# A change to a kernel

A Trainium2 kernel in raw Bass. Each change is traced through the code before it is run; then its result is given, and at the end why.

## The inputs

The reference program's inputs, by name, type and shape:

~~~text
x: float32 [12500, 128]
src: int32 [212500]
dst: int32 [212500]
edge_type_16: int32 [212500]
L0_gnn_weight: float32 [8, 128, 128]
L0_gnn_w_comp: float32 [16, 8]
L0_gnn_h_bias: float32 [128]
L1_gnn_W_neigh: float32 [128, 128]
L1_gnn_W_self: float32 [128, 128]
L1_gnn_b_self: float32 [128]
~~~

## The kernel

This version passes the check below. Parts that the changes do not touch are left out, as marked.

~~~python
import concourse.bass as bass
from concourse import mybir
from contextlib import ExitStack
import math
F32 = mybir.dt.float32
I32 = mybir.dt.int32
ALU = mybir.AluOpType
ACT = mybir.ActivationFunctionType
AX = mybir.AxisListType.X
BF16 = mybir.dt.bfloat16
DVE_ONLY = [mybir.EngineType.DVE]
P = 128
WIN = 16
SPAN = 21
CPG = 8
UNROLL = 8
SLOTS = 8
AHEAD = 6
WIDE_SLOTS = 4
TPH = 4
QUAD = TPH * P
# ... lines 22 to 27 stand in the diff
REACH = 64
MERGE = 2
FAR = 65536.0
EPS = 1e-5
def gnn_kernel(nc, x_in, src, dst, etype, weight, w_comp, h_bias, w_neigh, w_self, b_self, x1_rows, out):
# ... lines 33 to 40 left out
    etiles = -(-n_edges // (P * P))
    chunks = etiles * P
    groups = chunks // CPG
# ... lines 44 to 54 left out
    full_rows = ntiles * P
    nbodies = tiles_p // UNROLL
    assert nodes_p >= n_nodes + SPAN and rest_nodes > 0 and tiles_p == TPH * bodies
    last_quad = n_nodes // QUAD
    last_tiles = ntiles - last_quad * TPH
    HALF = UNROLL // 2
    DUOS = CPG // 2
    pairs = groups // 2
    assert full_ntiles == last_quad * TPH + 1
    def done_at(k):
        return groups if k == last_quad else (17 * (k + 1) + 3) // 2
    def front(g):
        return 0 if g < PLAIN else min(FRONT, max(2 * g - 2 - 2 * BEHIND, 0) // 17)
# ... lines 68 to 80 stand in the diff
        first_col.append(first_col[-1] + -(-room[-1] // MERGE) * MERGE)
    late_cols = first_col[-1]
    late_groups = -(-late_cols // CPG)
    widest = max(room)
    def piece(q, h):
        g0 = unit_at[q]
        before = sum(late_of(g) for g in range(g0, g0 + h))
        after = before + late_of(g0 + h)
# ... lines 89 to 99 left out
        spans_at.append(sum(1 for c, n in spans if c < j * CPG))
    ctx = ExitStack()
    with ctx:
        def sb(name, shape, dt=F32):
            return ctx.enter_context(nc.sbuf_tensor(name, shape, dt))
        def pb(name, shape):
            return ctx.enter_context(nc.psum_tensor(name, shape, F32))
        def sem(name):
            return ctx.enter_context(nc.semaphore(name))
# ... lines 109 to 113 left out
        rows = sb("rows", [P, SLOTS, CPG, d])
# ... lines 115 to 117 left out
        src_t = sb("src_t", [P, chunks + SLOTS * CPG], I32)
        rel_t = sb("rel_t", [P, chunks])
        base = sb("base", [1, chunks // 2], I32)
# ... lines 121 to 131 left out
        count_i = sb("count_i", [P, etiles + groups], I32)
        count_v = sb("count_v", [P, etiles + groups], I32)
        thr = sb("thr", [P, etiles + groups])
# ... lines 135 to 137 left out
        lates8 = sb("lates8", [P, etiles])
        verdict = sb("verdict", [P, 8])
        steps = sb("steps", [P, etiles * P])
        part_f = sb("part_f", [P, 2])
        loops_b = sb("loops_b", [P, chunks], BF16)
# ... lines 143 to 148 stand in the diff
        idx_l = picked_mem[:, 0:picked_cols].bitcast(I32)
        rel_l = picked_mem[:, picked_cols:2 * picked_cols]
        wb = picked_mem[:, 0:n_bases * d].rearrange("p (b o) -> p b o", b=n_bases)
        base_l = sb("base_l", [1, len(spans)], I32)
# ... lines 153 to 226 left out
        parts_i = second_layer(TPH * unit_cols).rearrange("p (v c) -> p v c", v=TPH).bitcast(I32)
# ... lines 228 to 234 left out
        picked_later = rdeg[:, 0, 0:etiles]
        apart = halves[:, 0:chunks].rearrange("p (t e) -> p t e", t=etiles)
        scratch = sums[:, 0:chunks]
# ... lines 238 to 296 left out
        w1 = Sweep("_o1")
# ... lines 298 to 311 left out
        s_dl = sem("s_dl")
# ... lines 313 to 317 left out
        s_trc = sem("s_trc")
        s_rowp = sem("s_rowp")
# ... lines 320 to 325 stand in the diff
        s_based = sem("s_based")
        s_order = sem("s_order")
# ... lines 328 to 334 left out
        with nc.Block(no_gpsimd_drain=True) as block:
# ... lines 336 to 362 left out
            def _(pool):
                nc.gpsimd.iota(lane_i[:, :], pattern=[[1, P]], base=0, channel_multiplier=0).then_inc(s_const, 1)
                nc.gpsimd.iota(part_i[:, :], pattern=[[0, 1]], base=0, channel_multiplier=1).then_inc(s_const, 1)
                nc.gpsimd.iota(count_i[:, 0:etiles], pattern=[[P, etiles]], base=0, channel_multiplier=1).then_inc(s_const, 1)
# ... lines 367 to 373 left out
                nc.gpsimd.memset(src_t[:, chunks:chunks + SLOTS * CPG], 0).then_inc(s_const, 1)
                pool.wait_ge(w1.idx_ready, 1)
                for s in range(AHEAD):
                    for c in range(CPG):
                        pool.indirect_dma_start(
                            out=rows[:, s, c, :], out_offset=None, in_=x_in,
                            in_offset=bass.IndirectOffsetOnAxis(ap=idx[:, s, c:c + 1], axis=0)).then_inc(first_in[s], 16)
            @block.scalar
            def _(act):
# ... lines 383 to 395 left out
                for k, (q, m) in enumerate(quads):
                    act.wait_ge(s_tr, k + 1)
                    nc.scalar.copy(src_t[:, q * P:(q + m) * P], tps[0][:, 0:m, :]).then_inc(s_trc, 1)
# ... lines 399 to 404 left out
            def _(dve):
# ... lines 406 to 421 left out
                nc.vector.tensor_scalar(padding[:, :], count_i[:, 0:etiles], float(full_chunks), None,
                                        ALU.is_ge).then_inc(s_dl, 1)
# ... lines 424 to 429 left out
                nc.vector.tensor_scalar(first_of_duo, even_lane, part_f[:, 0:1], None, ALU.is_equal)
                nc.vector.tensor_scalar(next_chunk, lanes[:, :], 1.0, part_f[:, 0:1], ALU.add, ALU.is_equal)
                nc.vector.tensor_scalar(next_tile, lanes[:, :], 1.0 - P, part_f[:, 0:1], ALU.add, ALU.is_equal)
                nc.vector.tensor_scalar(tri_f[:, :], lanes[:, :], part_f[:, 0:1], None, ALU.is_ge).then_inc(s_dl, 1)
# ... lines 434 to 441 stand in the diff
                dve.wait_ge(s_dl, 10)
                nc.vector.tensor_scalar(count_v[:, :], count_v[:, :], 16, None, ALU.arith_shift_right).then_inc(s_dl, 1)
                dve.wait_ge(s_dl, 11)
                nc.vector.tensor_scalar(thr[:, :], count_v[:, :], float(FRONT), float(QUAD), ALU.min,
                                        ALU.mult).then_inc(s_dl, 1)
                dve.wait_ge(s_dl, 12)
# ... lines 448 to 453 stand in the diff
                nc.vector.tensor_reduce(lo, dst_i, AX, ALU.min).then_inc(s_dl, 1)
                dve.wait_ge(s_dl, 15)
                nc.vector.tensor_scalar(lo, lo, float(n_nodes), None, ALU.min).then_inc(s_lo, 1)
                nc.vector.tensor_scalar(work1, dst_i, float(n_nodes), None, ALU.min).then_inc(s_dl, 1)
# ... lines 458 to 462 left out
                nc.vector.tensor_tensor(work2, work1, duo_lo[:, :].unsqueeze(2).to_broadcast([P, etiles, P]),
                                        ALU.subtract).then_inc(s_relf, 1)
                dve.wait_ge(s_srcf, 1)
                nc.vector.tensor_tensor(apart, work0, thr[:, 0:etiles].unsqueeze(2).to_broadcast([P, etiles, P]),
                                        ALU.is_ge).then_inc(s_dl, 1)
                nc.vector.scalar_tensor_tensor(out=xt[:, 0, :], in0=work1[:, etiles - 1, :], scalar=float(n_nodes),
                                               in1=work1[:, etiles - 1, :], op0=ALU.is_lt, op1=ALU.mult).then_inc(s_dl, 1)
                nc.vector.tensor_reduce(hi[:, 0:etiles - 1], work1[:, 0:etiles - 1, :], AX, ALU.max).then_inc(s_dl, 1)
                nc.vector.tensor_tensor(flat[:, :, 0:P - 1], work1[:, :, 1:P], work1[:, :, 0:P - 1],
                                        ALU.subtract).then_inc(s_order, 1)
                dve.wait_ge(s_next, 1)
                nc.vector.tensor_tensor(flat[:, :, P - 1], next_lo, work1[:, :, P - 1], ALU.subtract).then_inc(s_order, 1)
                dve.wait_ge(s_dl, 19)
                nc.vector.tensor_reduce(lates[:, :], apart, AX, ALU.add).then_inc(s_dl, 1)
                nc.vector.tensor_reduce(hi[:, etiles - 1:etiles], xt[:, 0, :], AX, ALU.max).then_inc(s_dl, 1)
                dve.wait_ge(s_order, 2)
# ... lines 479 to 484 stand in the diff
                                               op0=ALU.mult, op1=ALU.add).then_inc(s_dl, 1)
                dve.wait_ge(s_dl, 22)
                nc.vector.scalar_tensor_tensor(out=lates[:, :], in0=padding[:, :], scalar=20.0, in1=lates[:, :],
                                               op0=ALU.mult, op1=ALU.add).then_inc(s_dl, 1)
                dve.wait_ge(s_dl, 23)
                nc.vector.tensor_tensor(lates[:, :], lates[:, :], expected[:, :], ALU.subtract).then_inc(s_tot, 1)
                dve.wait_ge(s_tot, 1)
                nc.vector.tensor_tensor(lates[:, :], lates[:, :], picked_later, ALU.mult).then_inc(s_tot, 1)
                dve.wait_ge(s_tot, 2)
                nc.vector.tensor_tensor(apart, work0, work1, ALU.not_equal).then_inc(s_dl, 1)
                nc.vector.tensor_tensor(expected[:, :], hi, due[:, :], ALU.subtract).then_inc(s_dl, 1)
                nc.vector.tensor_tensor(due[:, :], due[:, :], duo_lo[:, :], ALU.subtract).then_inc(s_dl, 1)
                nc.vector.tensor_tensor(padding[:, :], hi, duo_lo[:, :], ALU.subtract).then_inc(s_dl, 1)
                dve.wait_ge(s_dl, 27)
                nc.vector.tensor_reduce(orders[:, 0:1], steps[:, :], AX, ALU.max).then_inc(s_dl, 1)
                nc.vector.tensor_reduce(orders[:, 1:2], due[:, :], AX, ALU.max).then_inc(s_dl, 1)
                nc.vector.tensor_reduce(verdict[:, 3:4], expected[:, :], AX, ALU.max).then_inc(s_dl, 1)
                nc.vector.tensor_reduce(wide, padding[:, :], AX, ALU.max).then_inc(s_lo, 1)
                nc.vector.tensor_tensor(apart, apart, flat, ALU.mult).then_inc(s_order, 1)
                nc.vector.tensor_reduce(orders[:, 3:4], steps[:, :], AX, ALU.min).then_inc(s_order, 1)
                dve.wait_ge(s_order, 6)
                nc.vector.tensor_reduce(orders[:, 4:5], apart.rearrange("p t e -> p (t e)"), AX, ALU.max).then_inc(s_order, 1)
                dve.wait_ge(s_dl, 30)
                nc.vector.tensor_scalar(orders[:, 0:1], orders[:, 0:1], -1.0, None, ALU.add).then_inc(s_order, 1)
                nc.vector.tensor_scalar(orders[:, 3:4], orders[:, 3:4], -1.0, None, ALU.mult).then_inc(s_order, 1)
# ... lines 510 to 513 left out
                nc.vector.tensor_reduce(late[:, 0:1], orders[:, :], AX, ALU.max).then_inc(s_dl, 1)
                dve.wait_ge(s_dl, 32)
                nc.vector.tensor_tensor(late[0:1, 0:1], late[0:1, 0:1], lo[0:1, 0:1], ALU.max).then_inc(s_order, 1)
                for k, (q, m) in enumerate(quads):
                    dve.wait_ge(s_trr, k + 1)
                    nc.vector.tensor_copy(rel_t[:, q * P:(q + m) * P].rearrange("p (t e) -> p t e", t=m),
                                          tps[1][:, 0:m, :]).then_inc(s_relc, 1)
                dve.wait_ge(s_chk, 1)
                seen = scratch[0:etiles, 2 * P:6 * P].rearrange("p (k e) -> p k e", k=TPH)
# ... lines 523 to 534 stand in the diff
                nc.vector.tensor_reduce(verdict[0:etiles, 5:6], seen[:, 0, :], AX, ALU.min).then_inc(s_dl, 1)
                dve.wait_ge(s_dl, 38)
                for i, s in enumerate(range(9, 17)):
                    n = P - s
                    last = nc.vector.tensor_tensor(wide_by[:, i, 0:n], seen[:, 3, s:s + n], seen[:, 2, 0:n],
                                                   ALU.subtract)
                    if i:
# ... lines 542 to 548 stand in the diff
                    n = P - s
                    if i:
                        last = nc.vector.scalar_tensor_tensor(out=wide_by[:, i, 0:n], in0=wide_by[:, i, 0:n],
                                                              scalar=float(1 - MERGE * (REACH + P)), in1=short_of[:, i, 0:n],
# ... lines 553 to 558 left out
                nc.vector.tensor_reduce(verdict[0:etiles, 7:8], wide_by.rearrange("p s c -> p (s c)"), AX,
                                        ALU.max).then_inc(s_dl, 1)
                nc.vector.tensor_scalar(verdict[0:etiles, 4:5], verdict[0:etiles, 4:5], -float(DRIFT), None,
# ... lines 562 to 568 stand in the diff
                                        ALU.add).then_inc(s_dl, 1)
                dve.wait_ge(s_dl, 47)
                nc.vector.tensor_reduce(late[0:etiles, 1:2], verdict[0:etiles, 3:8], AX, ALU.max).then_inc(s_dl, 1)
# ... lines 572 to 576 left out
                nc.vector.tensor_reduce(flags[0:1, 0:2], lbank[0][0:1, 0:2, :], AX, ALU.max).then_inc(s_dl, 1)
                dve.wait_ge(s_dl, 49)
                nc.vector.tensor_copy(span[0:1, 0:1], flags[0:1, 0:1]).then_inc(s_dl, 1)
                nc.vector.tensor_scalar(flags[0:1, 2:3], flags[0:1, 0:1], float(SPAN), None, ALU.is_lt).then_inc(s_dl, 1)
                dve.wait_ge(s_dl, 51)
                nc.vector.scalar_tensor_tensor(out=span[0:1, 1:2], in0=flags[0:1, 1:2], scalar=0.0,
                                               in1=flags[0:1, 2:3], op0=ALU.is_le, op1=ALU.mult).then_inc(s_dl, 1)
# ... lines 584 to 627 left out
        def gather_groups(pool, w, table, first=0):
            def body(i, us):
                for u in us:
# ... lines 631 to 636 left out
                    for c in range(real):
                        pool.indirect_dma_start(
                            out=rows[:, s, c, :], out_offset=None, in_=table,
                            in_offset=bass.IndirectOffsetOnAxis(ap=idx[:, s, c:c + 1], axis=0)
# ... lines 641 to 678 left out
        def load_relations_by_body(sp, w):
# ... lines 680 to 686 left out
            def last_half():
                e0 = full_chunks * P
                part = last_group_chunks * n_rels
# ... lines 690 to 838 left out
        def tile_factors(dve, n, k):
# ... lines 840 to 843 left out
            nc.vector.scalar_tensor_tensor(out=shift[:, :], in0=mv[:, :, 0], scalar=-1.0, in1=rstd[:, :],
                                           op0=ALU.mult, op1=ALU.mult).then_inc(n.factors, 1)
# ... lines 846 to 856 left out
        def store_last_rows(sp, n, table):
            sp.wait_ge(n.norm, last_quad + 2)
            sp.dma_start(table[last_quad * QUAD:full_ntiles * P, :], xout[:, 0, 0, :]).then_inc(n.stored_late, 16)
            sp.dma_start(table[full_ntiles * P:n_nodes, :], xout[0:rest_nodes, 0, 1, :]).then_inc(n.stored_late, 16)
        w2 = Sweep("_o2")
        n1, n2 = Norm("_o1"), Norm("_o2")
        with nc.If(in_order):
# ... lines 864 to 869 stand in the diff
            bases_kept = sem("bases_kept")
            columned = sem("columned")
# ... lines 872 to 874 left out
            split = sem("split")
# ... lines 876 to 889 left out
            stored1, stored2 = (n1.stored, n1.stored_late), (n2.stored, n2.stored_late)
# ... lines 891 to 899 left out
            parts_p = tps[0][:, 1:3, :].rearrange("p a b -> p (a b)").rearrange("p (v k) -> p v k", v=TPH)
# ... lines 901 to 933 left out
            def after(engine, semaphore, count):
                if count > 0:
                    engine.wait_ge(semaphore, count)
# ... lines 937 to 940 left out
            def stores(k):
                before = sum(16 * (copies(e) + 1) for e in range(k % 2, k + 1, 2))
                return before - (16 if k == last_quad else 0)
# ... lines 944 to 966 left out
            def in_unit(c):
                return max(q for q in range(units) if first_col[q] <= c)
            def unit_of(t):
                q = max(q for q in range(units) if first_turn[q] <= t)
                return q, t - first_turn[q]
            def cols_of(q):
# ... lines 973 to 983 stand in the diff
                return finals[k]
            means_at, products_at, outs_at = {}, {}, {}
# ... lines 986 to 1043 left out
            with nc.Block() as block:
                @block.sync
                def _(sp):
                    def relations(m, q):
# ... lines 1048 to 1055 left out
                        part = last_group_chunks * n_rels
# ... lines 1057 to 1137 left out
                    def load_closing():
                        sp.wait_ge(packed, turns)
                        for k in closing:
# ... lines 1141 to 1144 left out
                            else:
                                sp.dma_start(x_in_of(k)[:, 0, :], x1_rows[k0:full_ntiles * P, :]).then_inc(loaded_closing, 16)
# ... lines 1147 to 1163 left out
                def _(pool):
                    for g in range(AHEAD, groups):
                        if narrow(g):
                            after(pool, w1.z_done, g - SLOTS + 1)
                        else:
                            s = g % WIDE_SLOTS
                            before = [e for e in range(g) if (e % SLOTS // 2 if narrow(e) else e % WIDE_SLOTS) == s][-1]
                            if narrow(before):
                                pool.wait_ge(w1.z_done, before + 1)
                            else:
                                pool.wait_ge(rows_read, before - PLAIN + 1)
# ... lines 1175 to 1177 left out
                            if front(g) > (front(g - 1) if g > PLAIN else 0):
                                k = front(g) - 1
                                pool.wait_ge(stored1[k % 2], stores(k))
                        real = real_chunks(g)
                        for c in range(real):
                            k = g * CPG + c
                            if narrow(g):
                                gather = pool.indirect_dma_start(
                                    out=rows[:, g % SLOTS, c, :], out_offset=None, in_=x_in,
                                    in_offset=bass.IndirectOffsetOnAxis(ap=src_t[:, k:k + 1], axis=0))
                            else:
                                gather = pool.indirect_dma_start(
# ... lines 1190 to 1205 stand in the diff
                            ).then_inc(w2.gathered[j % SLOTS], 16 if c < real[-1] else 16 * (CPG - len(real) + 1))
                @block.scalar
                def _(act):
# ... lines 1209 to 1223 left out
                    def clear_quad(k):
                        n0 = k * QUAD
                        act.wait_ge(n1.product, k + 1)
                        nc.scalar.copy(mem[:, SHIFT + n0:SHIFT + n0 + QUAD],
                                       zero[:, 0:1].to_broadcast([P, QUAD])).then_inc(n1.zeroed, 1)
                        if k == last_quad:
                            act.wait_ge(last_degrees, 16)
                        else:
                            act.wait_ge(stored1[k % 2], stores(k))
                        nc.scalar.copy(mem[:, 2 * SHIFT + n0:2 * SHIFT + n0 + QUAD],
                                       bias_col[:, 0:1].to_broadcast([P, QUAD])).then_inc(n1.zeroed, 1)
                    for g in range(groups + 8):
                        if g < groups:
                            act.wait_ge(w1.z_done, g + 1)
# ... lines 1238 to 1240 left out
                        if g in loops_at:
                            q, m = quads[loops_at[g]]
                            act.wait_ge(s_loops, loops_at[g] + 1)
                            nc.scalar.copy(loops_b[:, q * P:(q + m) * P], loops_in[loops_at[g]][:, 0:m, :]).then_inc(s_loopc, 1)
# ... lines 1245 to 1274 left out
                def _(dve):
# ... lines 1276 to 1352 left out
                    def scale(g):
                        m = g // HALF
                        after(dve, rows_read, g - 5 - PLAIN)
                        nc.vector.tensor_tensor(
                            oh1[:, g % 6], rel_t[:, g * CPG:(g + 1) * CPG].unsqueeze(2).to_broadcast([P, CPG, SPAN]),
                            lane[:, :].unsqueeze(1).to_broadcast([P, CPG, SPAN]), ALU.is_equal).then_inc(w1.onehot, 1)
# ... lines 1359 to 1361 left out
                        nc.vector.tensor_tensor(
                            a[:, g % 4], oh1[:, g % 6].unsqueeze(2).to_broadcast([P, CPG, n_bases, SPAN]),
                            wcp[:, m % 2, g % HALF, :].rearrange("p (c b) -> p c b", c=CPG).unsqueeze(3)
                            .to_broadcast([P, CPG, n_bases, SPAN]), ALU.mult).then_inc(w1.a_ready, 1)
# ... lines 1366 to 1370 left out
                    def add_sums(g):
# ... lines 1372 to 1377 left out
                        for c in range(duos_of(g)):
                            target = kinds3[:, first:3, bass.ds(starts[c], SPAN)]
                            if c:
                                dve.wait_ge(w1.rmw, g * (DUOS - 1) + c)
# ... lines 1382 to 1384 left out
                    def mark_early():
                        half_cols = (groups - PLAIN) * CPG // 2
                        away_rows = steps[:, 0:half_cols]
                        dve.wait_ge(s_loopc, len(quads))
                        for part in range(2):
# ... lines 1390 to 1392 left out
                            nc.vector.tensor_tensor(
                                away_rows.rearrange("p (g c) -> p g c", c=CPG),
                                src_t[:, c0:c0 + half_cols].rearrange("p (g c) -> p g c", c=CPG),
                                thr[:, g0:g0 + half_cols // CPG].unsqueeze(2).to_broadcast([P, half_cols // CPG, CPG]),
                                ALU.is_ge).then_inc(marked, 1)
                            dve.wait_ge(marked, 2 + 2 * part)
                            nc.vector.scalar_tensor_tensor(out=src_t[:, c0:c0 + half_cols], in0=away_rows,
                                                           scalar=float(full_rows), in1=src_t[:, c0:c0 + half_cols],
# ... lines 1401 to 1406 stand in the diff
                    nc.vector.memset(mem[:, nodes_p:nodes_p + 2 * SHIFT], 0.0).then_inc(marked, 1)
                    dve.wait_ge(marked, 1)
                    for g in range(groups + 6):
                        if g % 2 and 3 <= g < groups:
                            add_sums(g - 3)
                            add_sums(g - 2)
                        if groups <= g < groups + 2:
                            add_sums(g - 2)
                        if g % HALF == 1 and g // HALF + 1 < 2 * bodies:
                            relations_onehot(g // HALF + 1)
                        if g + 2 < groups:
# ... lines 1418 to 1426 stand in the diff
                                                   op1=ALU.add).then_inc(ruled, 1)
                    nc.vector.tensor_copy(bself_p, bself[:, :]).then_inc(ruled, 1)
# ... lines 1429 to 1431 left out
                    dve.wait_ge(inverse, 1)
                    nc.vector.reciprocal(deg_cols[:, :], deg_cols[:, :]).then_inc(inverse, 1)
# ... lines 1434 to 1440 stand in the diff
                            target = oh2[:, j % 4]
                            rel = rel_l[:, c0:c0 + CPG]
                        after(dve, w2.z_done, j - 3)
                        for c, real, wide_by in ([(0, CPG, SPAN)] if j < PLAIN else real_runs(j)):
                            last = nc.vector.tensor_tensor(
                                target[:, c:c + real, 0:wide_by],
                                rel[:, c:c + real].unsqueeze(2).to_broadcast([P, real, wide_by]),
                                lanes_p[:, 0:wide_by].unsqueeze(1).to_broadcast([P, real, wide_by]), ALU.is_equal)
                        last.then_inc(w2.onehot, 1)
# ... lines 1450 to 1456 stand in the diff
                            skip_runtime_bounds_check_because="clamped to the number of nodes, and acc is padded")
                        dve.wait_ge(w2.z_done, j + 1)
                        after(dve, w2.group_added, j)
                        if owned(j + 2):
                            dve.wait_ge(closing_own, 2 * owned(j + 2))
                        for e, (c, wide_by) in enumerate(parts):
                            target = mem[:, bass.ds(starts[e], wide_by)]
                            if e:
                                dve.wait_ge(w2.rmw, steps_before(j) + e)
# ... lines 1466 to 1472 stand in the diff
                                                       scalar=float(full_rows), in1=loops_b[:, from_col],
                                                       op0=ALU.is_ge, op1=ALU.subtract).then_inc(step, 1)
                        nc.vector.tensor_copy(base_f[0:1, 0:n].rearrange("o (w e) -> o w e", e=2),
                                              base[0:1, from_col.start // 2:from_col.stop // 2].unsqueeze(2)
                                              .to_broadcast([1, n // 2, 2])).then_inc(bases_kept, 1)
                        dve.wait_ge(step, steps_of[q] + 1)
                        nc.vector.tensor_scalar(away[:, 0:n], late_b[:, 0:n], -float(P * P), float(P * P), ALU.mult,
                                                ALU.add).then_inc(step, 1)
                    def keep_totals(q):
                        n, from_col = wide_of(q), cols_of(q)
# ... lines 1483 to 1490 left out
                        dve.wait_ge(step, steps_of[q] + 3)
# ... lines 1492 to 1494 left out
                    def place(q):
# ... lines 1496 to 1498 left out
                        dve.wait_ge(step, steps_of[q] + 5)
                        nc.vector.tensor_scalar(place_i[:, 0, 0:n], pos_i[:, 0:n], P - 1, None, ALU.bitwise_and)
                        nc.vector.tensor_scalar(place_i[:, 1, 0:n], pos_i[:, 0:n], 7, None,
                                                ALU.arith_shift_right).then_inc(step, 1)
                        after(dve, split, first_turn[q])
                        dve.wait_ge(step, steps_of[q] + 6)
                        nc.vector.tensor_copy(place_b[:, :, 0:n], place_i[:, :, 0:n]).then_inc(step, 1)
                    def show_parts(q, part):
                        after(dve, split, first_turn[q] + part * UNROLL)
                        dve.wait_ge(step, steps_of[q] + 7 + part)
                        nc.vector.tensor_copy(parts_p, parts_i[:, :, part * UNROLL * CPG:(part + 1) * UNROLL * CPG]
                                              ).then_inc(step, 1)
                        dve.wait_ge(step, steps_of[q] + 8 + part)
                    def split_group(q, h):
                        t = first_turn[q] + h
                        col0, many = piece(q, h)
                        at = slice(h * CPG, (h + 1) * CPG)
                        shown = slice(h % UNROLL * CPG, (h % UNROLL + 1) * CPG)
                        one_col = to_col[:, t % UNROLL, 0:CPG * many].rearrange("p (c k) -> p c k", c=CPG)
                        after(dve, packed, t - UNROLL + 1)
                        nc.vector.tensor_tensor(
                            one_col, place_b[:, 1, at].unsqueeze(2).to_broadcast([P, CPG, many]),
                            lanes_p[:, col0:col0 + many].unsqueeze(1).to_broadcast([P, CPG, many]),
                            ALU.is_equal).then_inc(columned, 1)
                        nc.vector.tensor_tensor(
                            to_lane[:, t % UNROLL], place_b[:, 0, at].unsqueeze(2).to_broadcast([P, CPG, P]),
                            lanes_p.unsqueeze(1).to_broadcast([P, CPG, P]), ALU.is_equal)
                        dve.wait_ge(columned, t + 1)
                        nc.vector.tensor_tensor(
# ... lines 1528 to 1530 left out
                            ALU.mult).then_inc(split, 1)
                    def unpack(q):
                        n = room[q]
                        l0 = first_col[q] - first_col[0]
                        dve.wait_ge(packed, first_turn[q + 1])
# ... lines 1536 to 1551 left out
                        nc.vector.tensor_copy(base_1[0:1, 1:paired:MERGE], base_1[0:1, 0:paired:MERGE]).then_inc(based, 1)
                        nc.vector.tensor_scalar(base_l[0:1, w0:w0 + -(-n // MERGE)], base_1[0:1, 0:n:MERGE], -1.0,
                                                float(n_nodes), ALU.add, ALU.min).then_inc(unpacked, 1)
                    def unpack_last(q):
# ... lines 1556 to 1558 left out
                        dve.wait_ge(unpacked, 6 * q + 6)
                        nc.vector.tensor_tensor(rel_l[:, l0:l0 + n], dst_f[:, 0:n], late_base[q % 2][:, 0:n],
                                                ALU.subtract).then_inc(picked, 1)
                    def pick(t):
                        q, h = unit_of(t)
                        left = unit_len[q] - 1 - h
                        if h % UNROLL == 0:
                            show_parts(q, h // UNROLL)
                        split_group(q, h)
                        if h == 2 and q:
                            unpack(q - 1)
                        if h == 4 and q:
                            unpack_last(q - 1)
                        if left == 5 and q + 1 < units:
                            mark_late(q + 1)
                        if left == 2 and q + 1 < units:
# ... lines 1575 to 1610 left out
                def _(pe):
                    def rows_arrived(n, g):
                        pe.wait_ge(n.gathered[g % SLOTS], (g // SLOTS + 1) * 16 * CPG)
# ... lines 1614 to 1715 left out
                    def pack_group(q, h):
                        t = first_turn[q] + h
                        col0, many = piece(q, h)
# ... lines 1719 to 2001 left out
def kernel(**inputs):
# ... lines 2003 to 2014 left out
    x1_rows = nc.dram_tensor("x1_rows", (-(-n_nodes // step) * step, d), F32, kind="Internal").ap()
# ... lines 2016 to 2019 left out
~~~

## The check

Each version is built for the chip and then run in the instruction-level simulator with its race detector on. The run must end, and the outputs must be finite and agree with the reference within bounds. A version can fail by a data race, a semaphore race, a deadlock, NaN or inf, wrong values, a read of memory that it has not written, or a refusal by the build. The simulator fills memory that was never written with NaN and refuses most reads of bytes that still belong to an earlier tile.

## Change 1, to the kernel above

~~~diff
--- before.py
+++ after.py
@@ -22,6 +22,7 @@
 SHIFT = 3 * QUAD
 PLAIN = 24
 BEHIND = 6
+HELD = 1
 FRONT = 20
 DRIFT = 200
 LARGE = 16
@@ -68,13 +69,17 @@
     assert all((max(2 * g - 2 - 2 * BEHIND, 0) * 3856) >> 16 == max(2 * g - 2 - 2 * BEHIND, 0) // 17 for g in range(groups))
     assert all(done_at(front(g) - 1) + BEHIND <= g for g in range(groups) if front(g))
     early_share = 16.0 / 17.0 / n_nodes
+    first_packed = PLAIN - HELD
+    settled = last_quad - 1
+    def early_quads(g):
+        return settled if first_packed <= g < PLAIN else front(g)
     def late_of(g):
-        return P * CPG * (16.0 / 17.0 - early_share * QUAD * front(g))
-    unit_at = [PLAIN] + list(range(-(-(PLAIN + 1) // LARGE) * LARGE, groups + 1, LARGE))
+        return P * CPG * (16.0 / 17.0 - early_share * QUAD * early_quads(g))
+    unit_at = [first_packed] + list(range(-(-(PLAIN + 1) // LARGE) * LARGE, groups + 1, LARGE))
     units = len(unit_at) - 1
     unit_len = [unit_at[q + 1] - unit_at[q] for q in range(units)]
-    first_turn = [unit_at[q] - PLAIN for q in range(units + 1)]
-    assert unit_at[-1] == groups and all(n % UNROLL == 0 for n in unit_len)
+    first_turn = [unit_at[q] - first_packed for q in range(units + 1)]
+    assert unit_at[-1] == groups and unit_at[1] // LARGE == unit_at[0] // LARGE + 1 and HELD == 1
     room, first_col = [], [PLAIN * CPG]
     for q in range(units):
         room.append(math.ceil((sum(late_of(g) for g in range(unit_at[q], unit_at[q + 1])) + DRIFT) / P))
@@ -143,6 +148,9 @@
         base_rows = sb("base_rows", [etiles, P // 2], I32)
         duo_lo = sb("duo_lo", [P, etiles])
         loop_n = sb("loop_n", [P, etiles])
+        not_held = sb("not_held", [P, etiles])
+        held_idx = sb("held_idx", [P, HELD * CPG], I32)
+        held_rel = sb("held_rel", [P, HELD * CPG])
         orders = sb("orders", [P, 5])
         picked_cols = late_cols - PLAIN * CPG + CPG
         picked_mem = sb("picked_mem", [P, 2 * picked_cols])
@@ -320,6 +328,7 @@
         s_tot = sem("s_tot")
         s_chk = sem("s_chk")
         s_next = sem("s_next")
+        s_held = sem("s_held")
         s_duo = sem("s_duo")
         s_duov = sem("s_duov")
         s_base = sem("s_base")
@@ -434,8 +443,12 @@
                 dve.wait_ge(s_dl, 6)
                 nc.vector.tensor_scalar(count_v[:, :], count_i[:, :], 2.0, -2.0 - 2.0 * BEHIND, ALU.mult,
                                         ALU.add).then_inc(s_dl, 1)
-                nc.vector.tensor_scalar(picked_later, count_i[:, 0:etiles], float(PLAIN), None,
+                nc.vector.tensor_scalar(picked_later, count_i[:, 0:etiles], float(first_packed), None,
                                         ALU.is_ge).then_inc(s_dl, 1)
+                nc.vector.tensor_scalar(lates8[:, :], count_i[:, 0:etiles], float(first_packed), float(settled * QUAD),
+                                        ALU.is_equal, ALU.mult).then_inc(s_held, 1)
+                nc.vector.tensor_scalar(not_held[:, :], count_i[:, 0:etiles], float(first_packed), None,
+                                        ALU.not_equal).then_inc(s_held, 1)
                 nc.vector.tensor_scalar(due[:, :], count_i[:, 0:etiles], QUAD / 8.5, -QUAD / 8.5, ALU.mult, ALU.add).then_inc(s_dl, 1)
                 dve.wait_ge(s_dl, 9)
                 nc.vector.tensor_scalar(count_v[:, :], count_v[:, :], 0.0, 3856.0, ALU.max, ALU.mult).then_inc(s_dl, 1)
@@ -448,6 +461,9 @@
                 nc.vector.scalar_tensor_tensor(out=thr[:, :], in0=count_i[:, :], scalar=float(PLAIN), in1=thr[:, :],
                                                op0=ALU.is_ge, op1=ALU.mult).then_inc(s_dl, 1)
                 dve.wait_ge(s_dl, 13)
+                dve.wait_ge(s_held, 2)
+                nc.vector.tensor_tensor(thr[:, 0:etiles], thr[:, 0:etiles], lates8[:, :], ALU.add).then_inc(s_held, 1)
+                dve.wait_ge(s_held, 3)
                 nc.vector.tensor_scalar(expected[:, :], thr[:, 0:etiles], -early_share * P, P * 16.0 / 17.0, ALU.mult,
                                         ALU.add).then_inc(s_dl, 1)
                 dve.wait_ge(s_ids, 96)
@@ -479,6 +495,8 @@
                 nc.vector.tensor_reduce(loop_n[:, :], flat, AX, ALU.add).then_inc(s_order, 1)
                 dve.wait_ge(s_dl, 21)
                 dve.wait_ge(s_order, 3)
+                nc.vector.tensor_tensor(loop_n[:, :], loop_n[:, :], not_held[:, :], ALU.mult).then_inc(s_held, 1)
+                dve.wait_ge(s_held, 4)
                 nc.vector.tensor_tensor(lates[:, :], lates[:, :], loop_n[:, :], ALU.subtract).then_inc(s_order, 1)
                 dve.wait_ge(s_order, 4)
                 nc.vector.scalar_tensor_tensor(out=lates8[:, :], in0=padding[:, :], scalar=float(P), in1=lates[:, :],
@@ -523,12 +541,12 @@
                 nc.vector.tensor_copy(seen, checks[0:etiles, :, :]).then_inc(s_dl, 1)
                 nc.vector.tensor_copy(base_rows[:, :], duo_rows).then_inc(s_base, 1)
                 dve.wait_ge(s_dl, 33)
-                span8 = scratch[0:etiles, 0:P - 8]
+                span15 = scratch[0:etiles, 0:P - 15]
                 gap1 = scratch[0:etiles, 6 * P:7 * P - 1]
                 wide_by = xout.rearrange("p s t f -> p (s t f)")[0:etiles, 0:8 * P].rearrange("p (s c) -> p s c", s=8)
                 short_of = xin.rearrange("p s t f -> p (s t f)")[0:etiles, 0:8 * P].rearrange("p (s c) -> p s c", s=8)
                 nc.vector.memset(wide_by, -FAR).then_inc(s_dl, 1)
-                nc.vector.tensor_tensor(span8, seen[:, 1, 0:P - 8], seen[:, 1, 8:P], ALU.subtract).then_inc(s_dl, 1)
+                nc.vector.tensor_tensor(span15, seen[:, 1, 0:P - 15], seen[:, 1, 15:P], ALU.subtract).then_inc(s_dl, 1)
                 nc.vector.tensor_tensor(gap1, seen[:, 3, 0:P - 1], seen[:, 2, 1:P],
                                         ALU.subtract).then_inc(s_dl, 1)
                 nc.vector.tensor_reduce(verdict[0:etiles, 4:5], seen[:, 0, :], AX, ALU.max).then_inc(s_dl, 1)
@@ -542,7 +560,7 @@
                         last = nc.vector.tensor_tensor(short_of[:, i, 0:n], seen[:, 1, 0:n],
                                                        seen[:, 1, s - 1:s - 1 + n], ALU.subtract)
                 last.then_inc(s_dl, 1)
-                nc.vector.tensor_reduce(verdict[0:etiles, 6:7], span8, AX, ALU.max).then_inc(s_dl, 1)
+                nc.vector.tensor_reduce(verdict[0:etiles, 6:7], span15, AX, ALU.max).then_inc(s_dl, 1)
                 nc.vector.tensor_reduce(verdict[0:etiles, 3:4], gap1, AX, ALU.max).then_inc(s_dl, 1)
                 dve.wait_ge(s_dl, 41)
                 for i, s in enumerate(range(9, 17)):
@@ -562,7 +580,7 @@
                                         ALU.add).then_inc(s_dl, 1)
                 nc.vector.tensor_scalar(verdict[0:etiles, 5:6], verdict[0:etiles, 5:6], -1.0, -float(DRIFT), ALU.mult,
                                         ALU.add).then_inc(s_dl, 1)
-                nc.vector.tensor_scalar(verdict[0:etiles, 6:7], verdict[0:etiles, 6:7], float(P), None,
+                nc.vector.tensor_scalar(verdict[0:etiles, 6:7], verdict[0:etiles, 6:7], float(MERGE * P), None,
                                         ALU.add).then_inc(s_dl, 1)
                 dve.wait_ge(s_dl, 43)
                 nc.vector.tensor_scalar(verdict[0:etiles, 7:8], verdict[0:etiles, 7:8], float(MERGE * P), None,
@@ -864,6 +882,7 @@
             rows_read = sem("rows_read")
             counted = sem("counted")
             deg_done = sem("deg_done")
+            held_marked = sem("held_marked")
             last_degrees = sem("last_degrees")
             marked = sem("marked")
             late_seen = sem("late_seen")
@@ -973,11 +992,15 @@
                 return slice(unit_at[q] * CPG, unit_at[q + 1] * CPG)
             def wide_of(q):
                 return unit_len[q] * CPG
+            def plain_group(j):
+                return first_packed + j if j < HELD else j - HELD
             finals = []
             for k in range(all_quads):
                 last = done_at(k) - 1
-                if last >= PLAIN:
-                    q, h = unit_of(last - PLAIN)
+                if last < first_packed:
+                    last += HELD
+                else:
+                    q, h = unit_of(last - first_packed)
                     last = (first_col[q] + sum(piece(q, h)) - 1) // CPG
                 finals.append(last if k < 1 or k >= last_quad - 2 else max(last, finals[-1] + (1 if k == last_quad - 3 else 2)))
             def final_group(k):
@@ -1190,16 +1213,29 @@
                                     out=wide_rows[:, g % WIDE_SLOTS, c, :], out_offset=None, in_=table,
                                     in_offset=bass.IndirectOffsetOnAxis(ap=src_t[:, k:k + 1], axis=0))
                             gather.then_inc(w1.gathered[g % SLOTS], 16 if c < real - 1 else 16 * (CPG - real + 1))
-                    for k in (last_quad - 1, last_quad):
-                        pool.wait_ge(stored1[k % 2], stores(k))
                     for j in range(late_groups):
+                        if j < HELD:
+                            pool.wait_ge(held_marked, 1)
+                            pool.wait_ge(rows_read, max(e for e in range(groups) if e % WIDE_SLOTS == j // 2) - PLAIN + 1)
+                            for k in (settled - 2, settled - 1):
+                                pool.wait_ge(stored1[k % 2], stores(k))
+                            for c in range(CPG):
+                                pool.indirect_dma_start(
+                                    out=rows[:, j, c, :], out_offset=None, in_=x1_rows[0:settled * QUAD, :],
+                                    in_offset=bass.IndirectOffsetOnAxis(ap=held_idx[:, c:c + 1], axis=0)
+                                ).then_inc(w2.gathered[j], 16)
+                            continue
+                        if j == HELD:
+                            for k in (last_quad - 1, last_quad):
+                                pool.wait_ge(stored1[k % 2], stores(k))
                         after(pool, w2.z_done, j - SLOTS + 1)
                         real = late_chunks(j)
                         for c in real:
                             k = j * CPG + c
                             if k >= PLAIN * CPG and k in first_col:
                                 pool.wait_ge(picked, first_col.index(k) + 1)
-                            source = src_t[:, k:k + 1] if k < PLAIN * CPG else idx_l[:, k - PLAIN * CPG:k - PLAIN * CPG + 1]
+                            at = plain_group(j) * CPG + c if j < PLAIN else 0
+                            source = src_t[:, at:at + 1] if j < PLAIN else idx_l[:, k - PLAIN * CPG:k - PLAIN * CPG + 1]
                             pool.indirect_dma_start(
                                 out=rows[:, j % SLOTS, c, :], out_offset=None, in_=x1_rows[0:n_nodes, :],
                                 in_offset=bass.IndirectOffsetOnAxis(ap=source, axis=0)
@@ -1401,6 +1437,20 @@
                                                            op0=ALU.mult, op1=ALU.add).then_inc(marked, 1)
                         dve.wait_ge(marked, 5)
                         dve.sem_inc(late_seen, 1)
+                    def mark_held():
+                        cols = slice(first_packed * CPG, PLAIN * CPG)
+                        away_rows = steps[:, 0:HELD * CPG]
+                        dve.wait_ge(w1.z_done, PLAIN)
+                        nc.vector.tensor_scalar(held_idx[:, :], src_t[:, cols], float(settled * QUAD - 1), None,
+                                                ALU.min).then_inc(held_marked, 1)
+                        nc.vector.scalar_tensor_tensor(out=away_rows, in0=src_t[:, cols], scalar=float(settled * QUAD),
+                                                       in1=loops_b[:, cols], op0=ALU.is_ge,
+                                                       op1=ALU.max).then_inc(held_marked, 1)
+                        dve.wait_ge(held_marked, 2)
+                        nc.vector.scalar_tensor_tensor(out=held_rel[:, :], in0=away_rows, scalar=float(4 * WIN),
+                                                       in1=rel_t[:, cols], op0=ALU.mult, op1=ALU.add).then_inc(held_marked, 1)
+                        nc.vector.scalar_tensor_tensor(out=src_t[:, cols], in0=away_rows, scalar=float(full_rows),
+                                                       in1=src_t[:, cols], op0=ALU.mult, op1=ALU.add).then_inc(held_marked, 1)
                     relations_onehot(0)
                     scale(0)
                     scale(1)
@@ -1418,9 +1468,12 @@
                             scale(g + 2)
                         if g == PLAIN - UNROLL - 4:
                             mark_early()
+                        if g == PLAIN + UNROLL:
+                            mark_held()
                         if g in out_at:
                             quad_done(out_at[g])
                     dve.wait_ge(n1.zeroed, 2 * all_quads)
+                    dve.wait_ge(held_marked, 4)
                     nc.vector.tensor_copy(lanes_p, lanes[:, :]).then_inc(ruled, 1)
                     nc.vector.scalar_tensor_tensor(out=rel_t[:, 0:PLAIN * CPG], in0=loops_b[:, 0:PLAIN * CPG],
                                                    scalar=float(4 * WIN), in1=rel_t[:, 0:PLAIN * CPG], op0=ALU.mult,
@@ -1434,7 +1487,8 @@
                     def late_onehot(j):
                         if j < PLAIN:
                             target = oh1[:, j % 4]
-                            rel = rel_t[:, j * CPG:(j + 1) * CPG]
+                            from_col = plain_group(j) * CPG
+                            rel = held_rel[:, j * CPG:(j + 1) * CPG] if j < HELD else rel_t[:, from_col:from_col + CPG]
                         else:
                             c0 = (j - PLAIN) * CPG
                             dve.wait_ge(picked, in_unit(j * CPG + late_chunks(j)[-1]) + 1)
@@ -1450,7 +1504,8 @@
                     def add_late(j):
                         parts = [(2 * c, SPAN) for c in range(DUOS)] if j < PLAIN else \
                             [(c, P) for c, n in group_spans(j)]
-                        bases = base[0:1, j * DUOS:(j + 1) * DUOS] if j < PLAIN else \
+                        from_duo = plain_group(j) * DUOS if j < PLAIN else 0
+                        bases = base[0:1, from_duo:from_duo + DUOS] if j < PLAIN else \
                             base_l[0:1, spans_at[j]:spans_at[j + 1]]
                         _, starts = nc.values_load_multi_w_load_instructions(
                             bases, engines=DVE_ONLY, min_val=0, max_val=n_nodes,
@@ -1466,7 +1521,7 @@
                             sums_in = sums_of(j, c // 2, SPAN) if j < PLAIN else sums_of(j, c, wide_by)
                             add = nc.vector.tensor_tensor(target, target, sums_in, ALU.add)
                             add.then_inc(w2.rmw if e < len(parts) - 1 else w2.group_added, 1)
-                    steps_of = [first_turn[q] // UNROLL + 7 * q for q in range(units)]
+                    steps_of = [sum(-(-n // UNROLL) for n in unit_len[0:q]) + 7 * q for q in range(units)]
                     def mark_late(q):
                         n, from_col = wide_of(q), cols_of(q)
                         nc.vector.scalar_tensor_tensor(out=late_b[:, 0:n], in0=src_t[:, from_col],
~~~

### Trace

1. Hunks in order.
- Constants: `HELD = 1`.
- Planning: `first_packed` = 23, `settled = last_quad - 1`, `early_quads`, and new `unit_at`, `first_turn` and assert. `all(n % UNROLL == 0 ...)` goes.
- SBUF: `not_held`, `held_idx`, `held_rel`. Semaphore `s_held`.
- Prologue DVE: `picked_later` from 23, `lates8`, `not_held`, `thr` plus `lates8`, `loop_n` times `not_held`.
- Checks: `span8` becomes `span15`, and its verdict adds `MERGE * P`.
- Semaphore `held_marked`; `plain_group`; `finals`.
- Pool: late group 0 is gathered early through `held_idx`.
- DVE: `mark_held` at `g == PLAIN + UNROLL`, a wait for 4, remapped `late_onehot` and `add_late`, new `steps_of`.

2. Planning numbers. `-(-(24 + 1) // 16) * 16` is 32, so `unit_at` is [23, 32, 48, ...], `unit_len` is [9, 16, 16, ...] and `first_turn` is [0, 9, 25, ...]. The assert holds: 32 // 16 = 2 and 23 // 16 + 1 = 2. Unit 0 used to have 8 groups and now has 9, which is not a multiple of `UNROLL`.

3. Space. `not_held` takes `etiles` floats per partition, and the two held buffers take 8 words each, which is small. The total is not printed, so no sum can be formed.

4. Prologue, `s_held`. Are the new values ordered? The first two writes bring it to 2, `dve.wait_ge(s_held, 2)` precedes the add into `thr`, which brings it to 3, and `expected` waits for 3. `dve.wait_ge(s_dl, 13)` orders the earlier `thr` write. `lates8` is overwritten only after `s_held` reached 3, so its read is finished. The `loop_n` product follows `dve.wait_ge(s_order, 3)` and makes 4, and the subtract waits for 4. All increments come from one in-order engine. Closed.

5. `span15`. Its width is 113 in both inputs (`0:P - 15` and `15:P`), and the reduce names the same slice. The `scratch` columns shrink, so nothing new is overlapped. Closed.

6. Pool, j = 0. Is slot 0 free? It waits for `rows_read` of the last group with e % 4 == 0, and the code's own pairing `e % SLOTS // 2` maps wide slot 0 onto narrow slots 0 and 1. Are the rows stored? The waits on `stores(settled - 2)` and `stores(settled - 1)` cover both parities, and the gather reads `x1_rows[0:settled * QUAD, :]` with indices clamped to `settled * QUAD - 1`. Eight increments of 16 meet `16 * CPG`. The removed wait on the last two quads returns at `j == HELD`, before slots 1 to 7 are written. All first-sweep gathers precede this on the queue and do not depend on it. Closed.

7. `mark_held` at g = 32. `w1.z_done >= 24` means group 23 has arrived and been consumed, so its `src_t` columns 184:192 may change. `add_sums` has reached 29 by then, so the wait does not stall. `steps` is free because `mark_early` ends with `dve.wait_ge(marked, 5)`; `loops_b` was waited for there as well. Both writes that depend on `away_rows` follow `dve.wait_ge(held_marked, 2)`. The later change of `rel_t` waits for 4. Adding 64 to a relative position takes it out of the 21 lanes. Closed.

8. Remapping. `plain_group` gives 23 for j = 0, then 0 to 22 for j = 1 to 23. `late_onehot` uses `held_rel` for j = 0, and `add_late` uses duos 92:96 there. Gathers for j = 1 use `src_t` columns 0:8. These agree.

9. Step counting in the packing. Does `steps_of` match what has been issued when each unit starts? For unit q the printed lines give these offsets: `mark_late` adds 1, waits for `steps_of[q] + 1`, then adds another. `keep_totals` waits for +3. `place` waits for +5, adds the sixth, waits for +6 and adds the seventh. `show_parts(q, part)` waits for +7 + part, adds one, and waits for +8 + part. So a unit contributes 7 plus one per part shown, and `steps_of` sums exactly that: `steps_of[1]` is ceil(9 / 8) + 7 = 9. The total is right only once both parts of unit 0 have been shown.

10. When is part 1 of unit 0 shown? `pick(t)` has `if h % UNROLL == 0: show_parts(q, h // UNROLL)`, so at h = 0 and h = 8. When does unit 1 begin? `left = unit_len[q] - 1 - h` is 8 - h, and `if left == 5 and q + 1 < units: mark_late(q + 1)` fires at h = 3. So `mark_late(1)` comes on the DVE five turns before `show_parts(0, 1)`.

11. Values at h = 3. Unit 0 has given 7 steps and `show_parts(0, 0)` the eighth, so `step` is 8. The first instruction of `mark_late(1)` brings it to 9. Then `dve.wait_ge(step, steps_of[1] + 1)` asks for 10. The missing increment is the one in `show_parts(0, 1)`, behind this wait on the same engine. Could an omitted line supply it? The lines inside `keep_totals` and `place` are not printed in full, but they must already add up to the +3, +5 and +7 waits. Any surplus would have made those waits loose in the earlier version too.

12. The count against the earlier version. Unit 0 had 8 groups, one part, and `steps_of[1]` = 8 // 8 + 7 = 8. `mark_late(1)` came at h = 2 with `step` at 8, rose to 9, and waited for 9. For a unit of 16, part 1 is shown at h = 8 and `mark_late` comes at h = 10, again after it. Of these lengths only 9 puts the last part after the next unit's start. The removed assert on multiples of `UNROLL` had kept that out.

13. Consequence. The DVE stands at this wait. `columned` and `split` receive no more from it, so the packing and the second sweep starve behind it. It does not depend on timing, since the waiter is also the only engine that could issue the missing increment.

14. Another place: `show_parts(0, 1)` copies `parts_i` columns 64:128 while unit 0 fills 72. The writers of that memory are not printed, and execution does not reach this copy.

15. Weighing. The held gather, the marks and the prologue close by their waits. The step count of unit 0 is certain on every schedule once the `in_order` branch runs: a wait for 10 with only 9 available. The forecast is a deadlock.

Verdict before the run: it deadlocks (chance of passing: 4 in 100).

### Result

The version deadlocked.

~~~text
DeadlockException: Deadlock detected!
simulate(): machine quiescent with 44 timeline(s) still parked — deadlock:
  core 0 I-10023: parked on SemWait { wait: SyncWait { sync_type: semaphore, id: 208, ant_name: Some("q_turned_o2"), wait_mode: sem_ge_imm, wait_value: Some(1), wait_reg: None }, receive_overhead_ns: 8 }
  core 0 I-19829: parked on SemWait { wait: SyncWait { sync_type: semaphore, id: 248, ant_name: Some("pick_step"), wait_mode: sem_ge_imm, wait_value: Some(10), wait_reg: None }, receive_overhead_ns: 7 }
  core 0 I-31691: parked on SemWait { wait: SyncWait { sync_type: semaphore, id: 235, ant_name: Some("split"), wait_mode: sem_ge_imm, wait_value: Some(5), wait_reg: None }, receive_overhead_ns: 29 }
[cut]
~~~

## Trying a fix

Steps 10 to 12 found it: `pick_step`, wanted at 10, is `dve.wait_ge(step, steps_of[q] + 1)` in `mark_late(1)`, holding 9. The wait for `split` at 5 starves after four turns. The second part must be shown before h = 3, without displacing columns still unread.

~~~diff
--- before.py
+++ after.py
@@ -1559,8 +1559,12 @@
                         dve.wait_ge(step, steps_of[q] + 6)
                         nc.vector.tensor_copy(place_b[:, :, 0:n], place_i[:, :, 0:n]).then_inc(step, 1)
-                    def show_parts(q, part):
-                        after(dve, split, first_turn[q] + part * UNROLL)
+                    def part_of(q, h):
+                        lead = -unit_len[q] % UNROLL
+                        part = (h + lead) // UNROLL
+                        return part, max(part * UNROLL - lead, 0)
+                    def show_parts(q, part, start):
+                        after(dve, split, first_turn[q] + start)
                         dve.wait_ge(step, steps_of[q] + 7 + part)
-                        nc.vector.tensor_copy(parts_p, parts_i[:, :, part * UNROLL * CPG:(part + 1) * UNROLL * CPG]
+                        nc.vector.tensor_copy(parts_p, parts_i[:, :, start * CPG:(start + UNROLL) * CPG]
                                               ).then_inc(step, 1)
                         dve.wait_ge(step, steps_of[q] + 8 + part)
@@ -1569,5 +1573,6 @@
                         col0, many = piece(q, h)
                         at = slice(h * CPG, (h + 1) * CPG)
-                        shown = slice(h % UNROLL * CPG, (h % UNROLL + 1) * CPG)
+                        slot = h - part_of(q, h)[1]
+                        shown = slice(slot * CPG, (slot + 1) * CPG)
                         one_col = to_col[:, t % UNROLL, 0:CPG * many].rearrange("p (c k) -> p c k", c=CPG)
                         after(dve, packed, t - UNROLL + 1)
@@ -1618,6 +1623,7 @@
                         q, h = unit_of(t)
                         left = unit_len[q] - 1 - h
-                        if h % UNROLL == 0:
-                            show_parts(q, h // UNROLL)
+                        part, start = part_of(q, h)
+                        if h == start:
+                            show_parts(q, part, start)
                         split_group(q, h)
                         if h == 2 and q:
~~~

Unit 0 now shows groups 0 to 7 at h = 0 and groups 1 to 8 at h = 1, so `step` is 9 before `mark_late(1)` makes it 10. Both copies stay inside the 72 filled columns, and units of 16 are unchanged. No space is added. The likely risks are an unprinted line that still assumes eight groups in unit 0, or a second fault in the held gather, which the deadlock hid. Chance of passing: 66 in 100.

The patched version passed the check.

The pass confirms that unit 0's second part, shown at h = 1, lets the step count close; the patched version was not run on a chip. It cures the fault and keeps the nine-group unit. The price is repeated work: groups 1 to 7 are copied to `parts_p` twice, at h = 0 and h = 1. The try's "before h = 3" asks for more than the count needs: `pick` calls `show_parts` ahead of `mark_late` within one turn, so a second part shown at the start of h = 3 would supply the step as well. The feared left-out line assuming eight groups did not show, and the check found no second fault in the held gather.

## Why change 1 failed

The rule that decides the case is the code's own: an in-order stream must not wait on an increment that it issues itself further on. A correct total in `steps_of` does not help when a unit's last part is still to be shown.

Before the change, the assert that every `unit_len` is a multiple of `UNROLL` protected these lines, since each last part was then shown ahead of the next unit's `mark_late`.

A chip would hang too, though that is not run; the Trainium skill's page on debugging hangs names unsatisfiable semaphore waits as a usual cause.

The trace in hindsight. The forecast of a deadlock was right, and steps 10 and 11 decided it. Step 11 rested partly on left-out lines of `keep_totals` and `place`; the deadlock at that wait bears out the count. Step 14's doubt, a copy of columns 64:128 where unit 0 fills 72, was not reached in the failing run. The patched version does not have it: it copies columns 0:64 and then 8:72. It touches none of the lines closed in steps 4 to 8, and it passed.

To carry over. When a change alters how many semaphore steps a piece of work issues, or where it issues them, recount at each wait how many have been issued ahead of it, and not only how many the work gives in total. A unit whose length stops being a multiple of the unroll is one such case.
